# A change to a kernel

A Trainium2 kernel in raw Bass. Each change is traced through the code before it is run; then its result is given, and at the end why.

## The inputs

From the reference program:

~~~python
kernel_name = 'mk_seq_postln_d1_jaxref_r4_8a79c0'
~~~

The reference program's inputs, by name, type and shape:

~~~text
L0_attn_hidden_states: float32 [8, 1024, 256]
L0_attn_w_in: float32 [1024, 256]
L0_attn_w_conv: float32 [512, 1, 4]
L0_attn_w_xproj: float32 [96, 512]
L0_attn_w_dt: float32 [512, 64]
L0_attn_b_dt: float32 [512]
L0_attn_A_log: float32 [512, 16]
L0_attn_D: float32 [512]
L0_attn_w_out: float32 [256, 512]
L0_ffn_W_qkv: float32 [256, 768]
L0_ffn_b_qkv: float32 [768]
L0_ffn_W_gate: float32 [256, 8]
L0_ffn_b_gate: float32 [8]
L0_ffn_W_experts: float32 [8, 256, 256]
L0_ffn_b_experts: float32 [8, 256]
~~~

## The kernel

This version passes the check below. Parts that the changes do not touch are left out, as marked.

~~~python
from contextlib import ExitStack
import concourse.bass as bass
from concourse import mybir
F32 = mybir.dt.float32
BF16 = mybir.dt.bfloat16
F32R = mybir.dt.float32r
F16 = mybir.dt.float16
ALU = mybir.AluOpType
ACT = mybir.ActivationFunctionType
AX = mybir.AxisListType
P = 128
NB = 8
T = 1024
TT = T // P
H = 256
KH = H // P
DIN = 512
M = DIN // P
NS = 16
R = 64
KC = 4
PAD = KC - 1
HALF = 512
HEADS = 16
HD = H // HEADS
E = 8
QR = 3 * HD
# ... lines 28 to 33 left out
SEQ = (0, 2, 1, 3)
# ... lines 35 to 37 left out
Q_UP = 2.0 ** 15
XD = R + 2 * NS
QD = 64
# ... lines 41 to 46 left out
TB = 64
# ... lines 48 to 51 left out
VC = 32
EPS = 1e-5
# ... lines 54 to 67 left out
def mamba_phase(nc, d):
    with ExitStack() as ctx:
        def sb(name, shape, dt=F32):
            return ctx.enter_context(nc.sbuf_tensor(name, shape, dt))
        def sem(name):
            return ctx.enter_context(nc.semaphore(name))
        ps = ctx.enter_context(nc.psum_tensor("ps1", [P, 8, HALF], F32))
# ... lines 75 to 83 left out
        ident = sb("ident1", [P, P])
# ... lines 85 to 87 left out
        eps_col = sb("eps_col1", [P, 1])
# ... lines 89 to 111 left out
        s_const = sem("constants_ready1")
# ... lines 113 to 141 left out
        s_cr = tuple(sem(f"c_rep_loaded{g}") for g in range(CR))
        s_rep = tuple(sem(f"delta_rep_loaded{j}") for j in range(2 * QN))
# ... lines 144 to 152 left out
        s_o = sem("out_proj_done")
# ... lines 154 to 169 left out
        def _(sp):
# ... lines 171 to 177 left out
            def load_rep(b, m):
                sp.wait_ge(s_dl, b * M + (m + 1))
                sp.sem_inc(s_dls, 1)
# ... lines 181 to 185 left out
            def load_c(b, first, last):
                for n in range(first, last):
                    g = n % NG
                    sp.wait_ge(s_zc, b * U + (n * QN + CZ - (CR - 1) * QN))
                    if n == first:
                        sp.sem_inc(s_free_c, 1)
                    for q in range(QS):
                        sp.dma_start(c_rep[q * QD:(q + 1) * QD, n % CR, :],
                                     d["c"][ds(b, 1), g * QS + q, :].broadcast_to([QD, T])).then_inc(s_cr[n % CR], 16)
# ... lines 195 to 203 left out
            def units(b, more):
# ... lines 205 to 207 left out
                if more:
                    sp.wait_ge(s_o, (b + 1) * 4)
# ... lines 210 to 230 left out
            for r in range(2):
                sp.dma_start(eye[r * TB:(r + 1) * TB, :], d["ident"][0:TB, 0:TB]).then_inc(s_w, 16)
            sp.dma_start(ident[:, :], d["ident"]).then_inc(s_w, 16)
# ... lines 234 to 236 left out
            sp.wait_ge(s_const, 3)
# ... lines 238 to 250 left out
        def _(pool):
            pool.sem_inc(s_zc, CZ)
            pool.memset(one_col[:, :], 1.0).then_inc(s_const, 1)
            pool.memset(eps_col[:, :], EPS).then_inc(s_const, 1)
            pool.wait_ge(s_const, 2)
            pool.memset(w_dt[R:XD, :], 0.0).then_inc(s_const, 1)
            pool.wait_ge(s_const, 3)
            pool.memset(x_dbl[XD:XD + 1, :], 1.0).then_inc(s_const, 1)
            pool.wait_ge(s_const, 4)
            pool.memset(s_res[:, :, :], 0.0).then_inc(s_const, 1)
            pool.wait_ge(s_w, WEIGHTS)
            for m in range(M):
                pool.tensor_scalar(d_diag[:, m, :], ident[:, :], d_col[:, m:m + 1], None, ALU.mult).then_inc(s_const, 1)
            def conv(c):
# ... lines 265 to 268 left out
                for j in range(KC):
                    tap = tap_t if j else hs[:, m, :]
                    weight = w_conv[:, m, PAD - j:PAD - j + 1].broadcast_to([P, T - j])
                    mult = pool.tensor_tensor(tap[:, 0:T - j], h_raw[:, 0:T - j], weight, ALU.mult)
                    if j:
                        mult.then_inc(s_cvp, 1)
                        pool.wait_ge(s_cvp, at + (2 * j - 1))
                        pool.tensor_tensor(hs[:, m, j:T], hs[:, m, j:T], tap[:, 0:T - j], ALU.add).then_inc(s_cvp if j < KC - 1 else s_cvpd, 1)
# ... lines 277 to 289 left out
            with pool.Fori(0, NB - 1) as b:
# ... lines 291 to 294 left out
        def _(pe):
            pe.sem_inc(s_y, ZR // QN)
            pe.sem_inc(s_dbx, 1)
            def in_proj(col, bank, half, then):
                w, col = (w_hs, col) if col < M else (w_res, col - M)
                for k in range(KH):
                    mm = pe.matmul(ps[:, bank + half, :], w[:, k, col * P:(col + 1) * P],
                                   xT[:, k, half * HALF:(half + 1) * HALF], start=(k == 0), stop=(k == KH - 1))
                if half == 1:
                    mm.then_inc(then, 1)
            def dt_proj(m, to):
                for half in range(2):
                    mm = pe.matmul(ps[:, 2 * to + half, :], w_dt[:, m * P:(m + 1) * P],
                                   x_dbl[:, half * HALF:(half + 1) * HALF], start=True, stop=True)
                mm.then_inc(s_dt, 1)
            def turn_u(b, m, to):
                pe.wait_ge(s_u, b * M + (m + 1))
                for i in range(NI):
                    for r in range(2):
                        t = r * HALF + i * TB
                        mm = pe.matmul(ps[r * TB:(r + 1) * TB, 2 * to + i // 4, (i % 4) * P:(i % 4 + 1) * P], sp_w[:, t:t + TB],
                                       ident[:, :], start=True, stop=True)
                mm.then_inc(s_tr, 1)
            def dbx(b, k):
# ... lines 319 to 324 left out
                pe.sem_inc(s_free, 1)
                for i in range(NI):
                    for q in range(QS):
                        for r in range(2):
                            rows = slice(r * TB, (r + 1) * TB)
                            mm = pe.matmul(ps[q * QD:(q + 1) * QD, 2 + 2 * (k % 2) + r, i * TB:(i + 1) * TB],
                                           u_t[rows, i, m * P + j * QD:m * P + (j + 1) * QD],
                                           diag[rows, i, g * QS + q, :], start=True, stop=True)
                mm.then_inc(s_dbx, 1)
            def d_times_hs(m):
                for half in range(2):
                    pe.matmul(ps[:, half, :], d_diag[:, m, :], hs[:, m, half * HALF:(half + 1) * HALF],
                              start=True, stop=False, skip_group_check=True)
            def add(b, grp):
# ... lines 339 to 343 left out
                for half in range(2):
                    for j in range(QN):
                        mm = pe.matmul(ps[j * QD:(j + 1) * QD, half, :], eye[:, :],
                                       z[:, (grp * QN + j) % ZR, half * HALF:(half + 1) * HALF],
                                       start=False, stop=(g == NG - 1), skip_group_check=True)
                mm.then_inc(s_y, 1)
            def out_proj(b, t):
# ... lines 351 to 354 left out
                for m in range(M):
                    mm = pe.matmul(ps[:, 6 + a % 2, (t % 2) * H:(t % 2 + 1) * H],
                                   yg[:, m, t * P:(t + 1) * P], w_out[:, m, :], start=(m == 0), stop=(m == M - 1))
                if t % 2:
                    mm.then_inc(s_o, 1)
# ... lines 360 to 364 left out
            def prologue(c):
# ... lines 366 to 378 left out
                for n, m in enumerate(X_ORDER):
                    pe.wait_ge(s_hs, c * M + (n + 1))
                    for half in range(2):
                        mm = pe.matmul(ps[0:XD, 6 + half, :], w_xp[:, m, :], hs[:, m, half * HALF:(half + 1) * HALF],
                                       start=(n == 0), stop=(n == M - 1))
                mm.then_inc(s_xp, 1)
# ... lines 385 to 387 left out
                for i in range(NI):
                    for r in range(2):
                        t = r * HALF + i * TB
                        mm = pe.matmul(ps[r * TB:(r + 1) * TB, 4, i * NS:(i + 1) * NS], x_dbl[rows, t:t + TB],
                                       ident[rows, rows], start=True, stop=True)
                mm.then_inc(s_bt, 1)
# ... lines 394 to 441 left out
            with pe.Fori(0, NB - 1) as b:
# ... lines 443 to 452 left out
        def _(act):
# ... lines 454 to 459 left out
            act.sem_inc(s_da, AR)
            act.wait_ge(s_const, CONSTS)
            act.wait_ge(s_a, QS * M)
            act.activation(a_rep[:, :, :, :], a_rep[:, :, :, :], ACT.Copy, scale=-1.0).then_inc(s_a, 1)
# ... lines 464 to 477 left out
            def take_u(b, m):
                act.wait_ge(s_tr, b * M + (m + 1))
                act.activation(u_t[:, :, m * P:(m + 1) * P], pair(Y if m == 0 else XP).rearrange("p (i c) -> p i c", c=P),
                               ACT.Copy).then_inc(s_ut, 1)
# ... lines 482 to 491 left out
            def inv_std(b):
                act.wait_ge(s_ve, b + 1)
                act.activation(rstd[:, :], ln[:, 1, :], ACT.Ln, bias=eps_col[:, :]).then_inc(s_lv, 1)
                act.wait_ge(s_lv, b + 1)
                act.activation(rstd[:, :], rstd[:, :], ACT.Exp, scale=-0.5).then_inc(s_rs, 1)
            def ln_out(b, first, last):
# ... lines 498 to 500 left out
                for t in range(first, last):
                    act.wait_ge(s_xc, b * TT + (t + 1))
                    act.activation(x_nat[:, t, :], x_nat[:, t, :], ACT.Copy, scale=rstd[:, t:t + 1]).then_inc(s_x1, 1)
            def prologue(c):
                act.wait_ge(s_ih, c * M + 2)
                act.activation(h_raw, pair(IN), ACT.Copy).then_inc(s_he, 1)
# ... lines 507 to 510 left out
                act.activation(x_dbl[0:XD, :], pair(XP)[0:XD, :], ACT.Copy).then_inc(s_xd, 1)
# ... lines 512 to 547 left out
            with act.Fori(0, NB - 1) as b:
# ... lines 549 to 554 left out
        def _(dve):
            dve.sem_inc(s_z, SZ)
            dve.sem_inc(s_yg, 1)
            dve.wait_ge(s_w, WEIGHTS)
            dve.wait_ge(s_const, CONSTS)
            def conv(c, n):
# ... lines 561 to 564 left out
                for back in range(1, KC):
                    dve.wait_ge(s_cv, c * ((M - 1) * (KC - 1)) + (n * (KC - 1) + back))
                    dve.scalar_tensor_tensor(out=hs[:, m, back:T], in0=src[:, 0:T - back], scalar=w_conv[:, m, PAD - back:PAD - back + 1],
                                             in1=hs[:, m, back:T], op0=ALU.mult, op1=ALU.add)\
                       .then_inc(s_cv if back < KC - 1 else s_cvd, 1)
            def softplus(b, m):
                at = b * M + m
                to = delta[:, :]
# ... lines 573 to 575 left out
                dve.scalar_tensor_tensor(out=to, in0=pair(IN if m == 0 else XP), scalar=0.0, in1=to,
                                         op0=ALU.max, op1=ALU.add).then_inc(s_spc, 1)
                dve.wait_ge(s_spc, at * 2 + 2)
                dve.tensor_tensor(to, to, sp_e[:, :], ALU.subtract).then_inc(s_dl, 1)
                dve.wait_ge(s_dl, at + 1)
                dve.tensor_tensor(sp_w[:, :], to, hs[:, m, :], ALU.mult).then_inc(s_u, 1)
            def residual(b, a):
                dve.wait_ge(s_xn, (b + 1) * 16)
                dve.wait_ge(s_o, b * 4 + (a + 1))
                to = x_nat[:, 2 * a:2 * a + 2, :].rearrange("p t h -> p (t h)")
                dve.tensor_tensor(to, to, ps[:, 6 + a % 2, :], ALU.add).then_inc(s_r, 1)
# ... lines 587 to 597 left out
            def make_diag(c, part):
# ... lines 599 to 603 left out
                dve.tensor_tensor(diag[:, :, first:last, :],
                                  eye[:, :].unsqueeze(1).unsqueeze(1).broadcast_to([P, NI, 4, TB]),
                                  b_t[:, :, first:last].unsqueeze(3).broadcast_to([P, NI, 4, TB]), ALU.mult).then_inc(s_dg, 1)
# ... lines 607 to 639 left out
            with dve.Fori(0, NB - 1) as b:
# ... lines 641 to 648 left out
def attention_phase(nc, d):
    with ExitStack() as ctx:
        def sb(name, shape, dt=F32):
            return ctx.enter_context(nc.sbuf_tensor(name, shape, dt))
        def sem(name):
            return ctx.enter_context(nc.semaphore(name))
        ps = ctx.enter_context(nc.psum_tensor("ps2", [P, 8, HALF], F32))
        def pair(i):
            return ps[:, 2 * i:2 * i + 2, :].rearrange("p a b -> p (a b)")
        GV = H + E
        QUARTERS = P // VC
        w_qk = sb("w_qk", [P, 2, KH, 2 * H], F16)
        w_vg = sb("w_vg", [P, 2, KH, GV], F16)
        w_e = sb("w_e", [P, 2, KH, E * H], F16)
# ... lines 663 to 665 left out
        ident = sb("ident2", [P, P])
        low = sb("low", [P, E, E])
        eps_col = sb("eps_col2", [P, 1])
        x_in = sb("x_in", [P, TT, H])
        acc = sb("acc", [P, TT, H])
        x1T = sb("x1T", [P, 2, KH, T], F16)
        qk_parts = sb("qk_parts", [P, 2, 2, T], F16)
        q_st = sb("q_st", [P, HEADS, T], F16)
        k_st = sb("k_st", [P, HEADS, T], F16)
        v_all = sb("v_all", [P, TT, H])
        v_h = sb("v_h", [P, TT, VC])
# ... lines 677 to 682 left out
        m_hi = sb("m_hi", [P, TT], F16)
        m_parts = sb("m_parts", [P, 2, TT])
        m_rows = sb("m_rows", [2 * TT, P], F16)
        ones = sb("ones2", [P, P])
        tiny = sb("tiny", [P, 1])
        sq_e = sb("sq_e", [P, KH * E, H])
        diag_b = sb("diag_b", [P, 2 * KH, P])
# ... lines 690 to 696 stand in the diff
        sum_w = sb("sum_w", [P, KH, 2 + E])
        r_w = sb("r_w", [P, 2, 2 + E])
        probs = sb("probs", [P, TT, T])
        g_cmp = probs[:, 0, :].rearrange("p (s t e f) -> p s t e f", s=2, t=TT, e=E)
        combT = probs[0:E, 1, :]
        scaled = probs[:, 2, :].rearrange("p (s e n) -> p s e n", s=2, e=2)
        raw_e = probs[:, 0:4, :].rearrange("p t n -> p (t n)").rearrange("p (k n) -> p k n", k=KH)
        raw_qk = probs[:, 4, :].rearrange("p (k n) -> p k n", k=KH)
        raw_vg = probs[:, 5, 0:KH * GV].rearrange("p (k n) -> p k n", k=KH)
        o_sb = sb("o_sb", [P, T // QUARTERS])
        r_sum = sb("r_sum", [P, 2, QUARTERS, 1])
        att = sb("att", [P, TT, H])
        sq_qk = probs[:, 6, :].rearrange("p (k n) -> p k n", k=KH)
        sq_vg = probs[:, 7, 0:KH * GV].rearrange("p (k n) -> p k n", k=KH)
        stats = sb("stats2", [P, TT, 6])
        ln = sb("ln2", [P, 3, TT])
        rstd = sb("rstd2", [P, TT])
# ... lines 714 to 716 left out
        s_const = sem("constants_ready2")
# ... lines 718 to 760 left out
        s_mt = sem("max_transposed")
        s_mr = sem("max_rows_ready")
# ... lines 763 to 767 left out
        s_o = sem("o_taken")
        s_ot = sem("o_transposed")
        s_rc = sem("row_sum_inverted")
        s_nm = sem("head_normalised")
# ... lines 772 to 777 left out
        s_y = sem("out_tile_done")
        s_done = sem("out_stored")
        WEIGHTS = 16 * 5
# ... lines 781 to 787 stand in the diff
        block = ctx.enter_context(nc.Block())
        @block.sync
        def _(sp):
            def load_x(b):
                sp.dma_start(x_in[:, :, :], d["x1"][ds(b + 1, 1)].rearrange("o (t p) h -> p (o t) h", p=P)).then_inc(s_x, 16)
            load_x(0)
            sp.dma_start(ident[:, :], d["ident"]).then_inc(s_wq, 16)
# ... lines 795 to 798 left out
            for dst, src in ((b_e, d["b_e"]), (b_vg, d["b_vg"].broadcast_to([P, GV]))):
                sp.dma_start(dst[:, :], src).then_inc(s_w, 16)
            sp.dma_start(low[:, :, :], d["low"]).then_inc(s_w, 16)
            sp.sem_inc(s_done, 16)
            sp.sem_inc(s_md, 16)
            sp.sem_inc(s_qst[0], 16)
            sp.sem_inc(s_qst[1], 16)
            def store_parts(b, pair_of):
# ... lines 807 to 811 left out
                for i in range(KH):
                    sp.wait_ge(s_qst[i], b * (16 * KH) + (16 * pair_of + 32))
                    sp.sem_inc(s_mark, 1)
            def load_stacks(b, c):
                for j in range(3):
                    for g in range(2):
                        for stack, part, first in ((q_st, QPART[j], 0), (k_st, KPART[j], H)):
                            row = first + c * HC * HD
                            sp.dma_start(stack[g * RG + j * HD:g * RG + (j + 1) * HD, c * HC:(c + 1) * HC, :],
                                         d["qk"][part, row:row + HC * HD, :].rearrange("(h r) t -> r h t", r=HD)
                                         ).then_inc(s_stk[min(c, 1)], 16)
            def max_rows(b, h):
                sp.wait_ge(s_mr, b * HEADS + h + 2)
                for part in range(2):
                    for half in range(2):
                        row = half * RG + QR + part
                        sp.dma_start(q_st[row:row + 1, ds(h, 1), half * HALF:(half + 1) * HALF].rearrange("p o (c q) -> p (o c) q", q=P),
                                     m_rows[part * TT + half * 4:part * TT + half * 4 + 4, :]).then_inc(s_md, 16)
# ... lines 830 to 832 left out
            sp.wait_ge(s_const, CONSTS)
# ... lines 834 to 837 left out
            with sp.Fori(0, NB - 1) as b:
# ... lines 839 to 841 left out
                with sp.Fori(1, HEADS) as h:
# ... lines 843 to 849 left out
            with sp.Fori(0, HEADS) as h:
# ... lines 851 to 853 left out
        @block.gpsimd
        def _(pool):
            pool.sem_inc(s_pv, TT)
# ... lines 857 to 865 stand in the diff
            pool.wait_ge(s_const, 3)
            pool.memset(v_h[:, :, HD:VC], 0.0).then_inc(s_const, 1)
            pool.wait_ge(s_const, 4)
            pool.memset(v_h[:, :, HD:HD + 1], 1.0).then_inc(s_const, 1)
# ... lines 870 to 872 left out
            with pool.Fori(0, NB) as b:
                for i in range(EU // 2):
                    to = x_in[:, i // 2, :]
                    done = b * EU + 2 * i + 4
                    pool.wait_ge(s_ec, b * (EU // 2) + (i + 1))
                    if i == 6:
                        pool.wait_ge(s_eba, b * 5 + 3)
                    for e in range(2):
                        pool.wait_ge(s_pa, done + e)
                        pool.tensor_tensor(to, to, scaled[:, i % 2, e, :], ALU.add).then_inc(s_pa, 1)
                with pool.Fori(0, HEADS) as h:
                    pool.wait_ge(s_ve, (b + 1) * TT)
                    for first, last in ((0, 5), (5, TT)):
                        pool.wait_ge(s_pv, (b * HEADS + h) * TT + last)
                        pool.tensor_copy(v_h[:, first:last, 0:HD], v_all[:, first:last, ds(h * HD, HD)]).then_inc(s_vh, 1)
        @block.tensor
        def _(pe):
# ... lines 890 to 892 left out
            def scores(b, h, qt, half):
                g = b * HEADS + h
                if half == 1:
                    pe.wait_ge(s_mx, g * TT + (qt + 1))
                mm = pe.matmul(ps[:, 2 * (qt % 2) + half, :], head(q_st, half, QR, h, qt * P, P),
                               head(k_st, half, QR, h, half * HALF, HALF), start=True, stop=True)
                if half == 0:
                    mm.then_inc(s_sc, 1)
            def turn_max(b, h, normalised):
                pe.wait_ge(s_nm, normalised + 1)
                pe.wait_ge(s_mp, b * HEADS + h + 1)
                pe.transpose(ps[0:2 * TT, 7, 0:P], m_parts[:, :, :].rearrange("p c t -> p (c t)"), ident[:, :]).then_inc(s_mt, 1)
            def scores_t(b, h, kt, half):
                g = b * HEADS + h
                if kt == 0 and half == 0:
                    pe.wait_ge(s_md, g * 64 + 80)
                pe.wait_ge(s_p, g * (2 * TT) + (2 * kt + half + 1))
                pe.matmul(ps[:, 4 + half, :], head(k_st, half, QM, h, kt * P, P),
                          head(q_st, half, QM, h, half * HALF, HALF), start=True, stop=True).then_inc(s_st, 1)
            def weigh_v(b, h, kt):
                g = b * HEADS + h
                pe.wait_ge(s_p, g * (2 * TT) + (2 * kt + 4))
                if kt in (0, 5):
                    pe.wait_ge(s_vh, g * 2 + (1 + kt // 5))
                if kt == 0:
# ... lines 918 to 931 stand in the diff
                mm.then_inc(s_ot, 1)
            def turn_x(b, k):
                pe.wait_ge(s_x, (b + 1) * 16)
                pe.wait_ge(s_mx, b * (HEADS * TT) + 2)
                for t in range(TT):
                    mm = pe.transpose(ps[:, 2 * k + t // 4, (t % 4) * P:(t % 4 + 1) * P],
                                      x_in[:, t, k * P:(k + 1) * P], ident[:, :])
                mm.then_inc(s_xt, 1)
            def qk_proj(b, n, half):
                mt = SEQ[n]
                if n == 0:
                    pe.wait_ge(s_xte, (b + 1) * KH)
                if n >= 2:
                    pe.wait_ge(s_parts, b * (2 * KH) + (n - 1))
# ... lines 946 to 952 stand in the diff
                if t < 4:
                    pe.wait_ge(s_parts, b * (2 * KH) + (3 + t // 2))
                else:
                    pe.wait_ge(s_ve, b * TT + (t - 3))
                for i, (k, w, x) in enumerate(TERMS):
                    mm = pe.matmul(ps[:, t % 4, 0:GV], x1T[:, x, k, t * P:(t + 1) * P], w_vg[:, w, k, :],
                                   start=(i == 0), stop=(i == len(TERMS) - 1))
                mm.then_inc(s_v, 1)
            def step(b, h, before, ahead, front):
                turned = ahead or h == HEADS - PRE
                for kt in range(TT):
                    for half in range(2):
# ... lines 965 to 974 stand in the diff
                        turn_max(b, h + 1, b * HEADS + h - 1 if before else b * HEADS)
                    if before and kt == 6:
                        turn_o(b, h - 1, turned)
                    for work, args in front.get(kt, ()):
                        work(b + 1, *args)
            def heads(b, more):
                used(b, EU - 2)
                used(b, EU - 1)
                pe.wait_ge(s_stk[1], (b + 1) * (12 * 3 * 16))
                step(b, 0, False, True, {})
                for h in range(1, HEADS - PRE):
                    step(b, h, True, True, {})
                step(b, HEADS - 2, True, False, {} if not more else
                     {0: [(turn_x, (0,))], 1: [(turn_x, (1,))], 3: [(qk_proj, (0, 0))], 4: [(qk_proj, (0, 1))],
                      5: [(qk_proj, (1, 0))], 6: [(qk_proj, (1, 1))]})
                step(b, HEADS - 1, True, False, {} if not more else
                     {0: [(qk_proj, (2, 0))], 1: [(qk_proj, (2, 1))], 2: [(qk_proj, (3, 0))], 3: [(qk_proj, (3, 1))]})
                for kt in range(5, TT):
                    weigh_v(b, HEADS - 1, kt)
                if more:
                    for t in range(4):
                        v_proj(b + 1, t)
                turn_o(b, HEADS - 1)
            def used(b, u):
                pe.wait_ge(s_ec if u % 2 else s_ea, b * (EU // 2) + (u // 2 + 1))
            def experts(b):
                for t in range(4, TT):
                    v_proj(b, t)
                for t in range(TT):
                    for e2 in range(E // 2):
                        u = t * (E // 2) + e2
                        if EPREV[u] is not None:
                            used(b, EPREV[u])
                        if u == 3:
                            pe.wait_ge(s_nm, b * HEADS + 1)
                        if u == 4:
                            pe.wait_ge(s_ve, (b + 1) * TT)
                        for i, (k, w, x) in enumerate(TERMS):
                            mm = pe.matmul(ps[:, EBANK[u], :], x1T[:, x, k, t * P:(t + 1) * P],
# ... lines 1014 to 1025 stand in the diff
                        pe.wait_ge(s_cb, b + 1)
                        used(b, 4)
                        used(b, 5)
                        for q in range(TT):
                            mm = pe.transpose(ps[0:E, q // 4, (q % 4) * P:(q % 4 + 1) * P], comb[:, q, :], ident[:, :])
                        mm.then_inc(s_cbt, 1)
                    if t == 2:
                        pe.wait_ge(s_cbe, b + 1)
                        used(b, 6)
                        used(b, 7)
                        for q in range(TT):
                            mm = pe.matmul(ps[:, q // 2, (q % 2) * H:(q % 2 + 1) * H], combT[:, q * P:(q + 1) * P],
                                           b_e[:, :], start=True, stop=True)
                        mm.then_inc(s_eb, 1)
            pe.wait_ge(s_const, CONSTS)
# ... lines 1041 to 1051 left out
            for k in range(KH):
                mm = pe.matmul(ps[:, 6, 0:2 + E], ones[:, :], sum_w[:, k, :], start=(k == 0), stop=(k == KH - 1))
            mm.then_inc(s_vsum, 1)
# ... lines 1055 to 1058 left out
            experts(0)
            with pe.Fori(0, NB - 1) as b:
                heads(b, True)
                experts(b + 1)
            heads(NB - 1, False)
        @block.scalar
# ... lines 1065 to 1071 stand in the diff
                act.activation(to, to, ACT.Ln, scale=scale, bias=tiny[:, :]).then_inc(chain, 1)
                act.wait_ge(chain, done + 1)
                act.activation(to, to, ACT.Exp, scale=-0.5).then_inc(chain, 1)
            act.wait_ge(s_qs, 10)
# ... lines 1076 to 1079 left out
            act.activation(w_vg[:, 0, :, 0:H], raw_vg[:, :, 0:H], ACT.Copy, scale=r_w[:, 0, 0:1]).then_inc(s_wa, 1)
            act.activation(w_vg[:, 0, :, H:GV], raw_vg[:, :, H:GV], ACT.Copy, scale=r_w[:, 0, 1:2]).then_inc(s_wa, 1)
            for e in range(E):
                act.activation(w_e[:, 0, :, e * H:(e + 1) * H], raw_e[:, :, e * H:(e + 1) * H], ACT.Copy,
                               scale=r_w[:, 0, 2 + e:3 + e]).then_inc(s_wa, 1)
            def exp_unit(b, h, kt, half):
                g = b * HEADS + h
                act.wait_ge(s_st, g * (2 * TT) + (2 * kt + half + 1))
                act.wait_ge(s_pv, g * TT + (kt + 1))
                act.activation(probs[:, kt, half * HALF:(half + 1) * HALF], ps[:, 4 + half, :], ACT.Exp,
                               scale=e_scale[:, h:h + 1]).then_inc(s_p, 1)
            def take_o(b, h):
# ... lines 1092 to 1098 stand in the diff
                act.wait_ge(s_md, g * 64 + 16)
                act.activation(m_rows[:, :], ps[0:2 * TT, 7, 0:P], ACT.Copy).then_inc(s_mr, 1)
            def step(b, h, before, turned):
# ... lines 1102 to 1110 stand in the diff
                for h in range(1, HEADS - 1):
                    step(b, h, True, True)
                step(b, HEADS - 1, True, False)
                take_o(b, HEADS - 1)
            def inv_std(b):
                act.wait_ge(s_mv, b + 1)
                act.activation(rstd[:, :], ln[:, 1, :], ACT.Ln, bias=eps_col[:, :]).then_inc(s_lv, 1)
                act.wait_ge(s_lv, b + 1)
                act.activation(rstd[:, :], rstd[:, :], ACT.Exp, scale=-0.5).then_inc(s_rs, 1)
            def ln_out(b, first, last):
# ... lines 1121 to 1123 left out
                for t in range(first, last):
                    act.wait_ge(s_yc, b * TT + (t + 1))
                    act.activation(att[:, t, :], att[:, t, :], ACT.Copy, scale=rstd[:, t:t + 1]).then_inc(s_y, 1)
            def experts(b, late):
                act.wait_ge(s_gl, b + 1)
                act.activation(gate[:, :, :], gate[:, :, :], ACT.Exp).then_inc(s_ge, 1)
                act.wait_ge(s_cbs, b + 1)
                for u in range(1, EU, 2):
                    i = u // 2
                    act.wait_ge(s_ex, b * EU + (u + 1))
                    act.wait_ge(s_pa, b * EU + (2 * i + 2))
                    for e in range(2):
                        mul = act.activation(scaled[:, i % 2, e, :], ps[:, EBANK[u], e * H:(e + 1) * H], ACT.Copy,
                                             scale=comb_s[:, u // 4, 2 * (u % 4) + e:2 * (u % 4) + e + 1])
                    mul.then_inc(s_ec, 1)
                    if u == 7:
                        act.wait_ge(s_cbt, b + 1)
                        act.activation(combT, pair(0)[0:E, :], ACT.Copy).then_inc(s_cbe, 1)
                    if u == 17 and late is not None:
                        inv_std(late)
                    if u in (19, 21, 23, 25) and late is not None:
                        ln_out(late, u - 19, u - 17)
                    if u == EU - 3:
# ... lines 1147 to 1156 stand in the diff
        def _(dve):
            dve.sem_inc(s_mx, 2)
            dve.sem_inc(s_ot, 1)
            dve.sem_inc(s_nm, 1)
# ... lines 1161 to 1167 left out
            def split_qk(b, n):
                down = 1.0 / Q_UP
# ... lines 1170 to 1175 left out
            def split_max(b, h, stage):
                g = b * HEADS + h
                down = 1.0 / Q_UP
# ... lines 1179 to 1182 left out
                if stage == 1:
                    dve.wait_ge(s_ms, g * 2 + 2)
                    dve.wait_ge(s_mr, g + 1)
                    dve.tensor_copy(m_parts[:, 0, :], m_hi[:, :])
                    dve.tensor_tensor(m_parts[:, 1, :], m_rest[:, :], m_hi[:, :], ALU.subtract).then_inc(s_mp, 1)
            def take_max(b, h, qt, before):
                if before and qt < 2:
                    split_max(b, h - 1, qt)
                    if qt == 0:
                        dve.wait_ge(s_ms, (b * HEADS + h - 1) * 2 + 2)
                dve.wait_ge(s_sc, (b * HEADS + h) * TT + (qt + 1))
                dve.tensor_reduce(neg_max[:, qt:qt + 1], pair(qt % 2), AX.X, ALU.max, negate=True).then_inc(s_mx, 1)
            def normalise(b, h):
                g = b * HEADS + h
                o = ps[:, 7, 0:2 * P].rearrange("p (i j c) -> p i j c", i=2, c=VC)
                to = att[:, :, ds(h * HD, HD)].rearrange("p (j i) c -> p i j c", i=2)
                dve.wait_ge(s_ot, g + 2)
                dve.reciprocal(r_sum[:, :, :, :], o[:, :, :, HD:HD + 1]).then_inc(s_rc, 1)
                dve.wait_ge(s_rc, g + 1)
                dve.tensor_tensor(to, o[:, :, :, 0:HD], r_sum[:, :, :, :].broadcast_to([P, 2, QUARTERS, HD]),
                                  ALU.mult).then_inc(s_nm, 1)
            def step(b, h, before):
                for qt in range(TT):
                    take_max(b, h + PRE, qt, True)
                    if qt == TT - 1 and before:
                        normalise(b, h - 1)
            def heads(b, more):
                dve.wait_ge(s_done, (b + 1) * 16)
                step(b, 0, False)
                with dve.Fori(1, HEADS - PRE) as h:
                    step(b, h, True)
                for stage in range(2):
                    split_max(b, HEADS - 1, stage)
                if more:
                    take_x(b + 1, 0)
                    take_x(b + 1, 1)
                    split_qk(b + 1, 0)
                normalise(b, HEADS - 3)
                if more:
                    for mt in (1, 2, 3):
                        split_qk(b + 1, mt)
                normalise(b, HEADS - 2)
                if more:
                    for t in range(4):
                        take_v(b + 1, t)
                normalise(b, HEADS - 1)
            def add_experts(b, first, last):
                dve.wait_ge(s_nm, (b + 1) * HEADS + 1)
# ... lines 1231 to 1247 left out
            def experts(b, late):
# ... lines 1249 to 1254 left out
                dve.tensor_tensor(gate[:, :, :], gate[:, :, :], g_one[:, 0, :].unsqueeze(2).broadcast_to([P, TT, E]),
# ... lines 1256 to 1259 left out
                dve.reciprocal(g_one[:, 2, :], g_one[:, 1, :]).then_inc(s_g, 1)
                dve.wait_ge(s_g, at + 3)
                dve.tensor_tensor(gate[:, :, :], gate[:, :, :], g_one[:, 2, :].unsqueeze(2).broadcast_to([P, TT, E]),
                                  ALU.mult).then_inc(s_g, 1)
                dve.wait_ge(s_g, at + 4)
                other = gate[:, :, :].unsqueeze(2).broadcast_to([P, TT, E, E])
                own = gate[:, :, :].unsqueeze(3).broadcast_to([P, TT, E, E])
# ... lines 1267 to 1269 left out
                dve.tensor_tensor(g_cmp[:, 0, :, :, :], g_cmp[:, 0, :, :, :],
                                  low[:, :, :].unsqueeze(1).broadcast_to([P, TT, E, E]), ALU.mult).then_inc(s_g, 1)
# ... lines 1272 to 1279 left out
                dve.tensor_tensor(comb_s[:, :, :], comb[:, :, :], r_w[:, 1, 2:2 + E].unsqueeze(1).broadcast_to([P, TT, E]),
                                  ALU.mult).then_inc(s_cbs, 1)
                def join(t):
                    dve.wait_ge(s_pa, b * EU + (4 * t + 8))
                    dve.wait_ge(s_ea, b * (EU // 2) + (2 * t + 2))
# ... lines 1285 to 1287 left out
                for t in range(TT):
                    if late is not None and t < 4:
                        add_experts(late, 2 * t, 2 * t + 2)
                    for e2 in range(E // 2):
                        u = t * (E // 2) + e2
                        if e2 % 2 == 0:
                            i = b * (EU // 2) + u // 2
                            bank = ps[:, EBANK[u], :]
                            dve.wait_ge(s_ex, b * EU + (u + 1))
# ... lines 1297 to 1300 left out
                                dve.tensor_scalar(acc[:, t, :], bank[:, 0:H], comb_s[:, t, 0:1], None, ALU.mult).then_inc(s_es, 1)
                            else:
                                dve.wait_ge(s_ea, i)
# ... lines 1304 to 1311 stand in the diff
                                                     in1=acc[:, t, :], op0=ALU.mult, op1=ALU.add).then_inc(s_ea, 1)
                    if t < 4 and late is not None:
                        ln_sums(late, 2 * t, 2 * t + 2)
# ... lines 1315 to 1318 left out
                    if t == 2:
                        dve.wait_ge(s_eb, b + 1)
                        for to, first, last in ((x_in, 4, 6), (x_in, 6, 8), (x_in, 3, 4), (acc, 2, 3), (acc, 0, 2)):
                            if to is acc and first == 2:
                                dve.wait_ge(s_ea, b * (EU // 2) + 6)
                            if to is acc and first == 0:
                                dve.wait_ge(s_fa, b * TT + 2)
                            to = to[:, first:last, :].rearrange("p t h -> p (t h)")
                            bias = ps[:, first // 2, (first % 2) * H:(first % 2 + last - first) * H]
                            dve.tensor_tensor(to, to, bias, ALU.add).then_inc(s_eba, 1)
# ... lines 1329 to 1331 left out
            for mt in range(2 * KH):
                dve.tensor_scalar(diag_b[:, mt, :], ident[:, :], b_qk[:, mt:mt + 1], None, ALU.mult).then_inc(s_qs, 1)
            dve.wait_ge(s_qs, 1)
            dve.tensor_reduce(sum_qk[:, :, :], sq_qk.rearrange("p k (g c) -> p k g c", c=HD), AX.X, ALU.add).then_inc(s_qs, 1)
# ... lines 1336 to 1343 left out
            dve.tensor_reduce(r_qk[:, 1, :], b_sq.rearrange("p (g c) -> p g c", c=HD), AX.X, ALU.add).then_inc(s_qs, 1)
# ... lines 1345 to 1353 left out
            for k in range(KH):
                raw_g = raw_qk[:, k, :].rearrange("p (g c) -> p g c", c=HD)
                dve.scalar_tensor_tensor(out=raw_g, in0=raw_g, scalar=QW_UP, in1=r_qk[:, 0, :].unsqueeze(2).broadcast_to([P, groups, HD]),
                                         op0=ALU.mult, op1=ALU.mult).then_inc(s_qs, 1)
            b_g = b_row[:, :].rearrange("p (g c) -> p g c", c=HD)
            dve.scalar_tensor_tensor(out=b_g, in0=b_g, scalar=Q_UP, in1=r_qk[:, 0, :].unsqueeze(2).broadcast_to([P, groups, HD]),
# ... lines 1360 to 1364 left out
            dve.reciprocal(e_scale[:, :], e_scale[:, :]).then_inc(s_qs, 1)
            dve.wait_ge(s_qs, 17)
            dve.tensor_tensor(b_st[:, :], b_row[:, :], b_hi[:, :], ALU.subtract).then_inc(s_qs, 1)
            dve.tensor_scalar(e_scale[:, :], e_scale[:, :], HD ** -0.5 / Q_UP ** 2, None, ALU.mult)
            dve.wait_ge(s_qs, 18)
            dve.tensor_copy(b_st[0:1, :], b_hi[0:1, :])
# ... lines 1371 to 1380 left out
            dve.reciprocal(r_w[:, 1, :], r_w[:, 0, :]).then_inc(s_vi, 1)
# ... lines 1382 to 1391 left out
                dve.scalar_tensor_tensor(out=w_e[:, 1, :, e * H:(e + 1) * H], in0=raw_e[:, :, e * H:(e + 1) * H],
                                         scalar=r_w[:, 0, 2 + e:3 + e], in1=w_e[:, 0, :, e * H:(e + 1) * H],
                                         op0=ALU.mult, op1=ALU.subtract).then_inc(s_we, 1)
# ... lines 1395 to 1403 stand in the diff
                ln_sums(NB - 1, 2 * i, 2 * i + 2)
            ln_stats(NB - 1)
def build(nc, d):
    d["c"] = nc.dram_tensor("c_scratch", (NB, NS, T), F32, kind="Internal").ap()
    d["qk"] = nc.dram_tensor("qk_halves", (2, 2 * KH * P, T), F16, kind="Internal").ap()
    d["x1"] = nc.dram_tensor("x1_rows", (NB + 1, T, H), F32, kind="Internal").ap()
    mamba_phase(nc, d)
    attention_phase(nc, d)
def kernel(**inputs):
# ... lines 1413 to 1425 left out
    low = np.broadcast_to(np.tril(np.ones((E, E), np.float32), -1), (P, E, E))
    arrays = {
        "x": x, "xT": x.transpose(0, 2, 1),
        "w_in": a["L0_attn_w_in"].T, "w_xp": a["L0_attn_w_xproj"].T, "w_dt": a["L0_attn_w_dt"].T,
        "w_out": a["L0_attn_w_out"].T, "w_conv": per_channel(a["L0_attn_w_conv"][:, 0, :]),
        "b_dt": per_channel(a["L0_attn_b_dt"]), "d": per_channel(a["L0_attn_D"]),
        "a_log": per_channel(a["L0_attn_A_log"]),
        "ident": np.eye(P, dtype=np.float32), "row_sel": row_sel.reshape(3 * 2 * NS, 2 * NS, P).astype(ml_dtypes.bfloat16),
        "w_qk": qkv[:, 0:2 * H], "w_vg": np.concatenate([qkv[:, 2 * H:], a["L0_ffn_W_gate"]], axis=1),
        "b_qk": bq[0:2 * H].reshape(2 * KH, P).T, "b_vg": np.concatenate([bq[2 * H:], a["L0_ffn_b_gate"]])[None, :],
# ... lines 1436 to 1444 left out
    d["out"] = nc.dram_tensor("out", (NB, T, H), F32, kind="ExternalOutput").ap()
    d["x1"] = nc.dram_tensor("x1_scratch", (NB, T, H), F32, kind="Internal").ap()
    d["qk"] = nc.dram_tensor("qk_scratch", (3, 2 * KH * P, T), BF16, kind="Internal").ap()
# ... lines 1448 to 1450 left out
~~~

## The check

Each version is built for the chip and then run in the instruction-level simulator with its race detector on. The run must end, and the outputs must be finite and agree with the reference within bounds. A version can fail by a data race, a semaphore race, a deadlock, NaN or inf, wrong values, a read of memory that it has not written, or a refusal by the build. The simulator fills memory that was never written with NaN and refuses most reads of bytes that still belong to an earlier tile.

## Change 1, to the kernel above

~~~diff
--- before.py
+++ after.py
@@ -690,7 +690,7 @@
         b_row = sb("b_row", [P, 2 * H])
         b_hi = sb("b_hi", [P, 2 * H], F16)
         b_st = sb("b_st", [P, 2 * H], F16)
-        b_one = sb("b_one", [2, HALF], F16)
+        b_one = sb("b_one", [P, HALF], F16)
         sum_qk = sb("sum_qk", [P, KH, 2 * HEADS])
         r_qk = sb("r_qk", [P, 2, 2 * HEADS])
         e_scale = sb("e_scale", [P, HEADS])
@@ -781,7 +781,7 @@
         CONSTS = 5
         PRE = 2
         EU = TT * E // 2
-        EARLY = tuple(u for u in range(13, EU) if u % 2 or u in (16, 20, 22, 24, 26, 28))
+        EARLY = (13, 15, 18, 20, 22, 24, 26, 28)
         EBANK = tuple((u + 4) % 8 if u < 8 else 4 + u % 3 for u in range(EU))
         EPREV = tuple(max((v for v in range(u) if EBANK[v] == EBANK[u]), default=None) for u in range(EU))
         TERMS = tuple((k, w, x) for k in range(KH) for w, x in ((0, 0), (0, 1), (1, 0)))
@@ -857,9 +857,10 @@
             pool.sem_inc(s_pa, 4)
             pool.memset(ones[:, :], 1.0)
             pool.memset(tiny[:, :], 1e-30)
-            pool.memset(b_one[:, :], Q_UP)
-            pool.memset(eps_col[:, :], EPS).then_inc(s_const, 1)
+            pool.memset(eps_col[:, :], EPS)
+            pool.memset(b_one[:, :], 0.0).then_inc(s_const, 1)
             pool.wait_ge(s_const, 1)
+            pool.memset(b_one[0:2, :], Q_UP)
             pool.memset(k_st[QR - HD:RG, :, :], Q_UP).then_inc(s_const, 1)
             pool.wait_ge(s_const, 2)
             pool.memset(k_st[RG + QR - HD:P, :, :], Q_UP).then_inc(s_const, 1)
@@ -918,14 +919,14 @@
                     pe.wait_ge(s_o, g + 1)
                 n = T // QUARTERS
                 for j in range(QUARTERS):
-                    mm = pe.matmul(ps[VC * j:VC * (j + 1), 6, 0:n], v_h[:, kt, :], probs[:, kt, j * n:(j + 1) * n],
+                    mm = pe.matmul(ps[VC * j:VC * (j + 1), 6, h % 2 * n:(h % 2 + 1) * n], v_h[:, kt, :], probs[:, kt, j * n:(j + 1) * n],
                                    start=(kt == 0), stop=(kt == TT - 1), skip_group_check=True)
                 mm.then_inc(s_pv, 1)
             def turn_o(b, h, turned=False):
                 g = b * HEADS + h
                 if turned:
                     pe.wait_ge(s_mr, g + 4)
-                pe.wait_ge(s_o, g + 2)
+                pe.wait_ge(s_o, g + 3)
                 pe.wait_ge(s_nm, g + 1)
                 for i in range(2):
                     mm = pe.transpose(ps[:, 7, i * P:(i + 1) * P], o_sb[:, i * P:(i + 1) * P], ident[:, :])
@@ -946,7 +947,7 @@
                 for i, (k, w, x) in enumerate(TERMS):
                     pe.matmul(ps[:, 2 * (n % 2) + half, :], w_qk[:, w, k, mt * P:(mt + 1) * P],
                               x1T[:, x, k, half * HALF:(half + 1) * HALF], start=(i == 0), stop=False)
-                mm = pe.matmul(ps[:, 2 * (n % 2) + half, :], b_st[0:2, mt * P:(mt + 1) * P], b_one[:, :], start=False, stop=True)
+                mm = pe.matmul(ps[:, 2 * (n % 2) + half, :], b_st[:, mt * P:(mt + 1) * P], b_one[:, :], start=False, stop=True)
                 if half == 1:
                     mm.then_inc(s_qk, 1)
             def v_proj(b, t):
@@ -965,10 +966,8 @@
                         scores_t(b, h, kt, half)
                         if ahead:
                             scores(b, h + PRE, kt, 1 - half)
-                    if before and kt < 2:
+                    if before and kt < 3:
                         weigh_v(b, h - 1, 5 + kt)
-                    if before and kt == 1:
-                        weigh_v(b, h - 1, TT - 1)
                     if kt >= 3:
                         weigh_v(b, h, kt - 3)
                     if turned and kt == 3:
@@ -1014,12 +1013,12 @@
                                            w_e[:, w, k, e2 * 2 * H:(e2 + 1) * 2 * H], start=(i == 0), stop=(i == len(TERMS) - 1))
                         mm.then_inc(s_ex, 1)
                         if u in EARLY:
-                            unit = EARLY.index(u)
+                            unit = 2 * EARLY.index(u)
                             if unit == 0:
                                 pe.wait_ge(s_stk[0], (b + 1) * (12 * 16))
                                 pe.wait_ge(s_eba, (b + 1) * 5)
-                            for half in range(2):
-                                scores(b, unit // TT, unit % TT, 1 - half)
+                            for half in range(4):
+                                scores(b, unit // TT, unit % TT + half // 2, 1 - half % 2)
                             if unit == TT + 4:
                                 turn_max(b, 0, b * HEADS)
                     if t == 1:
@@ -1065,7 +1064,7 @@
         def _(act):
             act.sem_inc(s_p, 2)
             act.sem_inc(s_mr, 1)
-            act.sem_inc(s_o, 1)
+            act.sem_inc(s_o, 2)
             act.wait_ge(s_w, WEIGHTS)
             act.wait_ge(s_const, CONSTS)
             def inv_sqrt(to, chain, done, scale):
@@ -1092,7 +1091,7 @@
                 g = b * HEADS + h
                 act.wait_ge(s_pv, g * TT + 2 * TT)
                 act.wait_ge(s_ot, g + 1)
-                act.activation(o_sb[:, :], ps[:, 6, 0:T // QUARTERS], ACT.Copy).then_inc(s_o, 1)
+                act.activation(o_sb[:, :], ps[:, 6, h % 2 * (T // QUARTERS):(h % 2 + 1) * (T // QUARTERS)], ACT.Copy).then_inc(s_o, 1)
             def take_max(b, h):
                 g = b * HEADS + h
                 act.wait_ge(s_mt, g + 1)
@@ -1102,9 +1101,9 @@
                 for kt in range(TT):
                     for half in range(2):
                         exp_unit(b, h, kt, half)
-                        if before and kt == 2 and half == 0:
+                        if before and kt == 3 and half == 1:
                             take_o(b, h - 1)
-                        if turned and kt == 4 and half == 0:
+                        if turned and kt == 4 and half == 1:
                             take_max(b, h + 1)
             def heads(b):
                 step(b, 0, False, True)
@@ -1147,10 +1146,10 @@
                         take_max(b, 0)
                 act.wait_ge(s_pa, (b + 1) * EU + 4)
             experts(0, None)
-            with act.Fori(0, NB - 1) as b:
+            heads(0)
+            with act.Fori(1, NB) as b:
+                experts(b, b - 1)
                 heads(b)
-                experts(b + 1, b)
-            heads(NB - 1)
             inv_std(NB - 1)
             ln_out(NB - 1, 0, TT)
         @block.vector
@@ -1304,8 +1303,9 @@
                                 dve.scalar_tensor_tensor(out=acc[:, t, :], in0=bank[:, 0:H], scalar=comb_s[:, t, 2 * e2:2 * e2 + 1],
                                                          in1=acc[:, t, :], op0=ALU.mult, op1=ALU.add).then_inc(s_es, 1)
                         if u in EARLY:
-                            unit = EARLY.index(u)
-                            take_max(b, unit // TT, unit % TT, unit >= TT)
+                            unit = 2 * EARLY.index(u)
+                            for unit in (unit, unit + 1):
+                                take_max(b, unit // TT, unit % TT, unit >= TT)
                         if e2 % 2 == 0:
                             dve.wait_ge(s_es, i + 1)
                             dve.scalar_tensor_tensor(out=acc[:, t, :], in0=bank[:, H:2 * H], scalar=comb_s[:, t, 2 * e2 + 1:2 * e2 + 2],
@@ -1395,9 +1395,11 @@
             for t in range(4):
                 take_v(0, t)
             experts(0, None)
-            with dve.Fori(0, NB - 1) as b:
+            heads(0, True)
+            with dve.Fori(1, NB - 1) as b:
+                experts(b, b - 1)
                 heads(b, True)
-                experts(b + 1, b)
+            experts(NB - 1, NB - 2)
             heads(NB - 1, False)
             for i in range(4):
                 add_experts(NB - 1, 2 * i, 2 * i + 2)
~~~

### Trace

1. The hunks, in order.
- `b_one` grows from [2, HALF] to [P, HALF] F16.
- `EARLY` shrinks from 16 entries to 8.
- Pool: `b_one` is zeroed whole, then rows 0:2 get `Q_UP`; the first `s_const` increment moves.
- `weigh_v` writes half `h % 2` of bank 6, 256 columns each.
- `turn_o` waits `s_o >= g + 3`.
- The bias matmul of `qk_proj` contracts all 128 rows of `b_st` and `b_one`.
- PE `step`: `weigh_v(h-1, 7)` moves from kt 1 to kt 2.
- PE `experts`: two score units per `EARLY` entry (banks 0 to 3).
- ACT seeds `s_o` with 2; `take_o` reads half `h % 2` of bank 6.
- ACT `step`: `take_o` moves to kt 3 half 1, `take_max` to kt 4 half 1.
- ACT and DVE batch loops are rotated; DVE takes two `take_max` per entry.

2. `b_one` on Pool. Is the `Q_UP` write ordered after the zero fill? The zero fill carries `.then_inc(s_const, 1)` and `pool.wait_ge(s_const, 1)` precedes `pool.memset(b_one[0:2, :], Q_UP)`. Closed. That memset has no increment of its own; the next one sits on the `k_st` memset. The Trainium skill's GPSIMD Engine Reference states that core k serves partitions 16k to 16k+15 and takes instructions in turn, so core 0 runs the `b_one[0:2]` write before its part in the `k_st` memset, whose completion needs all eight cores. PE waits `s_const >= CONSTS`. The number of increments is unchanged. A [2, N] tile already reserves its bytes on all partitions, so space does not grow.

3. The bias matmul. Are rows 2 to 127 of `b_st` written? `dve.tensor_tensor(b_st[:, :], b_row[:, :], b_hi[:, :], ALU.subtract)` writes every row, a finite residual, and those rows meet zeros in `b_one`. The sum is unchanged. Both operands are F16 in SBUF from partition 0. The first writer of `b_row` and the writer of `b_hi` are left out.

4. `EARLY` units. Entries give unit 0, 2, …, 14; each runs `scores` for qt = `unit % TT` and `unit % TT + 1`, halves 1 then 0. u=13: head 0, qt 0 and 1; u=22: unit 8, head 1, qt 0 and 1; u=28: unit 14, head 1, qt 6 and 7. All 16 units are covered. `unit == TT + 4` = 12 occurs at u=26, so `turn_max(b, 0, …)` still runs. For u ≥ 8 `EBANK` is 4 to 6, clear of banks 0 to 3. Each half-1 matmul waits `s_mx >= g*TT + qt + 1`; with the seed of 2 this is the `take_max` two units back, same bank pair. At u=15 PE needs qt 0 and 1 taken; DVE takes them at its u=13, needing only `s_sc` 1 and 2. `turn_max` at u=26 needs `s_mp >= 1`, raised by `split_max` stage 1 in DVE unit 9 at u=22. No cycle appears.

5. Loop rotation. ACT runs experts(0), heads(0), then experts(b, b-1), heads(b) for b = 1 to 7: the old sequence. DVE likewise, ending `experts(7, 6)`, `heads(7, False)`. ACT's `heads` passes `h` from a Python `range`, and so does PE's, so `h % 2` is a constant.

6. `s_o` counts. With seed 2, `s_o` = 2 + number of `take_o` done; `take_o(g)` brings it to g + 3. `turn_o` waits g + 3, which is `take_o(g)`: `o_sb` is ready. The unchanged wait in `weigh_v` at kt 0, `pe.wait_ge(s_o, g + 1)`, meant g copies done under seed 1, that is `take_o(g-1)`. Under seed 2 it means g − 1 copies, that is only `take_o(g-2)`. That frees the same half of bank 6. It leaves `take_o(g-1)` free to overlap `weigh_v(g, 0)`.

7. Is `take_o(g-1)` ordered with `weigh_v(g, ·)` some other way? Take b=0, step h=1.
- PE, kt 3: `scores_t(1,3,0)`, `scores_t(1,3,1)`, then `weigh_v(b, 1, 0)`. Its waits: `s_p >= 16 + 4` = 20 (seed 2, so 18 exps: head 1, kt 0 both halves), `s_vh`, `s_o >= 2` (the seed). `scores_t(1,3,1)` waited `s_p >= 16 + 8` = 24, the exp of head 1, kt 2, half 1.
- ACT: `take_o(b, 0)` now follows `exp_unit(1, 3, 1)`. Its waits: `s_pv >= 16` (seed 8 plus eight `weigh_v` of head 0, done at PE kt 2) and `s_ot >= 1`. Neither covers `weigh_v(1, 0)`, whose increment makes `s_pv` 17. The preceding `exp_unit` waits `s_st` for `scores_t(1,3,1)`, issued before `weigh_v(1,0)`, and `s_pv >= 8 + 4`.
- So neither side waits for the other. PE writes `ps[32j:32j+32, 6, 256:512]` for j = 0 to 3, all four quadrants; ACT reads `ps[:, 6, 0:256]`.
- At kt 4, `scores_t(1,4,1)` waits `s_p >= 16 + 10` = 26, the exp just before `take_o` on ACT. `weigh_v(1,1)` follows with `s_p >= 22`. It is released as ACT turns to `take_o(0)`, and no wait on `s_o` holds it.

8. Do disjoint columns make this safe? The Trainium skill's page PSUM — Partial Sum Buffer states that a TensorE write and a ScalarE read in one bank and quadrant collide whether the bytes are the same or in disjoint columns, and that PSUM is to be guarded by bank and quadrant, not by address. Bank 6 is one 2 KiB bank of 512 fp32 columns, and both halves lie in it. The pair is unordered in every step with `before` set, first at b=0, h=1, last at b=7, h=15. The old code ordered it through `s_o >= g + 1` with seed 1. This is a PSUM bank conflict.

9. Accumulation bits in bank 6. Does `start=(kt == 0)` of head h clear the open group of head h−1? `weigh_v(h-1, 7)` is issued at kt 2 and `weigh_v(h, 0)` at kt 3; the skill's page TensorE: Matmul & The Clock Gate states that matmuls start and end in program order. The earlier group is closed, and only bits are cleared, so its data survive.

10. Deadlock check on the moved waits. `exp_unit(h, kt)` needs `s_pv >= g*TT + kt + 1`, that is `weigh_v(h-1, kt)`; for kt 7 this is done at PE kt 2, well before. `turn_o(h-1)` at PE kt 6 needs `take_o(h-1)`, run at ACT kt 3, and, where `turned` is set, `s_mr >= g + 4` for g of head h−1. ACT's `take_max(h+1)` at kt 4 half 1 needs `s_mt` from `turn_max` at PE kt 3, which precedes it. `take_o` needs `s_ot >= g + 1`, the `turn_o` of the head before, done a step earlier. The final `turn_o(b, 15)` waits for the final `take_o`, which needs only `weigh_v(15, 7)`. No wait is left unmet.

11. Weighing. The `b_one`, `EARLY` and loop changes close on printed lines, and no deadlock or value error was found. One fault stands: ACT's read of one half of bank 6 and PE's writes to the other half lack any ordering on every schedule, from the second head of batch 0. The run is expected to stop there on a bank conflict.

Verdict before the run: it fails with a data race (chance of passing: 10 in 100).

### Result

The version failed with a data race.

~~~text
PsumBankConflict: PSUM bank conflict (core 0): Activation READ(ps2) and the earlier PE WRITE(ps2) both use PSUM bank 6, partitions 0-31, and nothing orders them: the earlier instruction is PE instruction #19232 and engine Activation is only synchronized with PE instructions through #19230.
Prior Instruction I-9353 :  PE Matmult wait:S[o_taken]>=R[PE_tmp_9123] out=[dt.float32@ps2_set+3328:[[4096, 32], [1, 256]]] in=[dt.float32@probs_set:[[8192, 128], [1, 256]], dt.float32@v_h_set:[[256, 128], [1, 32]]] start_tensor_calc=True stop_tensor_calc=False tile_size=(128, 32) tile_position=(0, 0) 
Current Instruction I-14200 : ACT Activation wait:S[o_transposed]>=1 out=[dt.float32@o_sb_set:[[256, 128], [1, 256]]] in=[dt.float32@ps2_set+3072:[[4096, 128], [1, 256]], 0, 1, 0] func=ActivationFunctionType.Copy  update:S[o_taken]++1
~~~

## Trying a fix

Steps 6 to 8 found it. PE's write at ps2+3328 is head 1's half; Activation reads +3072, head 0's. The read is synchronized only through #19230, not #19232. Seed 2 makes `g + 1` one copy short; `weigh_v` has to wait for `g + 2`.

~~~diff
--- before.py
+++ after.py
@@ -917,5 +917,5 @@
                     pe.wait_ge(s_vh, g * 2 + (1 + kt // 5))
                 if kt == 0:
-                    pe.wait_ge(s_o, g + 1)
+                    pe.wait_ge(s_o, g + 2)
                 n = T // QUARTERS
                 for j in range(QUARTERS):
~~~

With seed 2, `g + 2` counts `take_o(g-1)`, so each head's first bank 6 write follows that read. Head 0 of batch 0 passes on the seed. No cycle arises: `take_o(h-1)` needs `scores_t(h,3,1)`, `weigh_v(h-1,7)` and `turn_o(h-2)`, all issued before `weigh_v(h,0)`. Bank boundaries between batches also count correctly. The remaining risk is a fault later in the run, in the paired score units or rotated loops, that the early stop hid. Chance of passing: 89 in 100.

The patched version passed the check.

The run confirms that the conflict is gone and that no other fault stopped this version; it was not run on a chip. The patch cures the fault: `take_o(g-1)` now precedes `weigh_v(g, 0)`. It gives up the overlap between that copy and the next head's writes, so the two column halves of bank 6 are never in use at once. No run tested the remaining hunks alone.

## Why change 1 failed

The rule comes from the Trainium skill's page PSUM — Partial Sum Buffer: two engines in one bank and quadrant collide even on disjoint columns. A chip is harmed wherever the two overlap, with status 1004 and wrong reads. Before the change, `pe.wait_ge(s_o, g + 1)` under seed 1 held PE's first write of a head until ACT's copy of the head before was complete.

The trace in hindsight. The forecast was right. Steps 6 to 8 decided it and named the exact pair; the counts 20, 24, 16, 17, 26 and 22 recompute.

Step 10 is false in one place: the final `take_o` "needs only `weigh_v(15, 7)`". It also waits for `s_ot >= g + 1`, met by `turn_o` of head 14.

Step 3 rested on the left-out writers of `b_row` and `b_hi`. Step 4 rested partly on left-out lines of `split_max`. So step 11 says too much where it has the `b_one` and `EARLY` changes close on printed lines. The patched version keeps the `b_one`, bias-matmul, `EARLY` and batch-loop changes and passed with them, though none was tested alone. It ran to the end without a deadlock, and with a stricter wait than the one step 10 had to consider. The trace named no second fault, and the run showed none.

To carry over. When a PSUM result is double-buffered by columns inside one bank and a semaphore seed is raised to let the writer run ahead, recount which read the unchanged wait now stands for. The reader and the writer must be ordered per bank and quadrant, or use different banks.
